# Prologue schedule around the first tile's post-mixer phase: placement of the dequantisation steps and of the GpSimd reciprocal-root steps

A Trainium2 kernel in raw Bass, reviewed for correctness before it was run.

## The reference

~~~python
import numpy as np
import jax
import jax.numpy as jnp
def _softmax(x, axis=-1):
    return jax.nn.softmax(x, axis=axis)
def _gelu(x):
    return jax.nn.gelu(x, approximate=True)
def _silu(x):
    return jax.nn.silu(x)
def _sigmoid(x):
    return jax.nn.sigmoid(x)
def _layernorm(x, axis=-1, eps=1e-05):
    m = jnp.mean(x, axis=axis, keepdims=True)
    v = jnp.var(x, axis=axis, keepdims=True)
    return (x - m) / jnp.sqrt(v + eps)
def _scatter_add(tgt, idx, src, axis=0):
    return tgt.at[idx].add(src)
def _segment_sum(src, seg, n):
    return jax.ops.segment_sum(src, seg, n)
kernel_name = 'mk_adaln_d1_jaxref_r4_ca555a'
def setup_inputs(seed: int=0):
    np.random.seed(seed)
    _w = jnp.asarray
    def _L0_attn_setup():
        import jax, jax.numpy as jnp
        import numpy as np
        B, T, D, R = (8, 512, 512, 4)
        key = jax.random.key(seed)
        ks = jax.random.split(key, 9)
        u = jax.random.normal(ks[0], (B, T, D), dtype=jnp.float32)
        a = 3.0 + 0.2 * jax.random.uniform(ks[1], (D,), dtype=jnp.float32)
        b = 0.02 * jax.random.normal(ks[2], (D,), dtype=jnp.float32)
        c = 0.02 * jax.random.normal(ks[3], (D,), dtype=jnp.float32)
        d = 0.02 * jax.random.normal(ks[4], (D,), dtype=jnp.float32)
        gate_w = jax.random.normal(ks[5], (D, D), dtype=jnp.float32) / np.float32(np.sqrt(D))
        gate_b = jnp.zeros((D,), dtype=jnp.float32)
        d_lr_u = 0.02 * jax.random.normal(ks[6], (D, R), dtype=jnp.float32)
        d_lr_v = 0.02 * jax.random.normal(ks[7], (R, D), dtype=jnp.float32)
        return {'u': u, 'a': a, 'b': b, 'c': c, 'd': d, 'gate_w': gate_w, 'gate_b': gate_b, 'd_lr_u': d_lr_u, 'd_lr_v': d_lr_v}
    _L0_attn_in = _L0_attn_setup()
    def _L0_ffn_setup():
        import jax, jax.numpy as jnp
        import numpy as np
        _FP4_LUT = jnp.array([0.0, 0.5, 1.0, 1.5, 2.0, 3.0, 4.0, 6.0, -0.0, -0.5, -1.0, -1.5, -2.0, -3.0, -4.0, -6.0], dtype=jnp.float32)
        GROUP_SIZE = 128
        EPS = 1e-06
        def _dequant_fp4(packed_i32, scales_f16, group_size):
            out_f, in_p = packed_i32.shape
            w = packed_i32.astype(jnp.uint32)
            shifts = jnp.arange(8, dtype=jnp.uint32) * 4
            nib = w[:, :, None] >> shifts & jnp.uint32(15)
            vals = _FP4_LUT[nib.astype(jnp.int32)].reshape(out_f, in_p * 8)
            s = scales_f16.astype(jnp.float32).T
            s_full = jnp.repeat(s, group_size, axis=1)
            return vals * s_full
        key = jax.random.key(seed)
        k1, k2, k3, k4, k5 = jax.random.split(key, 5)
        B, S, H, I = (4, 512, 512, 1408)
        x = jax.random.normal(k1, (B, S, H), dtype=jnp.float32)
        gate_up_packed = jax.random.randint(k2, (2 * I, H // 8), 0, 2147483647, dtype=jnp.int32)
        gate_up_scales = jax.random.uniform(k3, (H // GROUP_SIZE, 2 * I), dtype=jnp.float32).astype(jnp.float16)
        down_packed = jax.random.randint(k4, (H, I // 8), 0, 2147483647, dtype=jnp.int32)
        down_scales = jax.random.uniform(k5, (I // GROUP_SIZE, H), dtype=jnp.float32).astype(jnp.float16)
        return {'x': x, 'gate_up_packed': gate_up_packed, 'gate_up_scales': gate_up_scales, 'down_packed': down_packed, 'down_scales': down_scales}
    _L0_ffn_in = _L0_ffn_setup()
    _L0_c = _w((lambda *s: np.random.randn(*s).astype(np.float32) * 0.05)(4, 512))
    _L0_wmod = _w((lambda *s: np.random.randn(*s).astype(np.float32) * 0.05)(512, 6 * 512) * 512 ** (-0.5))
    _d = {'L0_attn_u': _L0_attn_in['u'], 'L0_attn_a': _L0_attn_in['a'], 'L0_attn_b': _L0_attn_in['b'], 'L0_attn_c': _L0_attn_in['c'], 'L0_attn_d': _L0_attn_in['d'], 'L0_attn_gate_w': _L0_attn_in['gate_w'], 'L0_attn_gate_b': _L0_attn_in['gate_b'], 'L0_attn_d_lr_u': _L0_attn_in['d_lr_u'], 'L0_attn_d_lr_v': _L0_attn_in['d_lr_v'], 'L0_ffn_gate_up_packed': _L0_ffn_in['gate_up_packed'], 'L0_ffn_gate_up_scales': _L0_ffn_in['gate_up_scales'], 'L0_ffn_down_packed': _L0_ffn_in['down_packed'], 'L0_ffn_down_scales': _L0_ffn_in['down_scales'], 'L0_c': _L0_c, 'L0_wmod': _L0_wmod}
    _x0 = _d['L0_attn_u']
    _d['L0_attn_u'] = jax.random.normal(jax.random.fold_in(jax.random.key(seed), 1), (4, 2048, 512), dtype=_x0.dtype)
    del _x0
    return _d
def reference(L0_attn_u, L0_attn_a, L0_attn_b, L0_attn_c, L0_attn_d, L0_attn_gate_w, L0_attn_gate_b, L0_attn_d_lr_u, L0_attn_d_lr_v, L0_ffn_gate_up_packed, L0_ffn_gate_up_scales, L0_ffn_down_packed, L0_ffn_down_scales, L0_c, L0_wmod):
    def _L0_attn_ref(u, a, b, c, d, gate_w, gate_b, d_lr_u, d_lr_v):
        import jax, jax.numpy as jnp
        import numpy as np
        B, T, D, R = (8, 512, 512, 4)
        Bs, Ts, Ds = u.shape
        rank = d_lr_u.shape[1]
        g = jax.nn.sigmoid(jnp.einsum('btd,ed->bte', u, gate_w) + gate_b)
        u_g = u * g
        aa = jnp.tanh(a)
        u_mean = jnp.mean(u_g, axis=1, keepdims=True)
        d_lr = u_mean @ d_lr_u @ d_lr_v / max(1.0, float(rank))
        d_eff = d + d_lr
        G = jnp.cumprod(jnp.broadcast_to(aa, (Ts, Ds)), axis=0)
        bu = b * u_g
        G_safe = G.at[0].set(jnp.maximum(G[0], 1e-06))
        z = bu / G_safe
        s = G * jnp.cumsum(z, axis=1)
        y = c * s + d_eff * u_g
        return y
    def _L0_ffn_ref(x, gate_up_packed, gate_up_scales, down_packed, down_scales):
        import jax, jax.numpy as jnp
        import numpy as np
        _FP4_LUT = jnp.array([0.0, 0.5, 1.0, 1.5, 2.0, 3.0, 4.0, 6.0, -0.0, -0.5, -1.0, -1.5, -2.0, -3.0, -4.0, -6.0], dtype=jnp.float32)
        GROUP_SIZE = 128
        EPS = 1e-06
        def _dequant_fp4(packed_i32, scales_f16, group_size):
            out_f, in_p = packed_i32.shape
            w = packed_i32.astype(jnp.uint32)
            shifts = jnp.arange(8, dtype=jnp.uint32) * 4
            nib = w[:, :, None] >> shifts & jnp.uint32(15)
            vals = _FP4_LUT[nib.astype(jnp.int32)].reshape(out_f, in_p * 8)
            s = scales_f16.astype(jnp.float32).T
            s_full = jnp.repeat(s, group_size, axis=1)
            return vals * s_full
        I = gate_up_packed.shape[0] // 2
        w_gu = _dequant_fp4(gate_up_packed, gate_up_scales, GROUP_SIZE)
        w_down = _dequant_fp4(down_packed, down_scales, GROUP_SIZE)
        gate_up = jnp.einsum('bsh,oh->bso', x, w_gu)
        gate, up = (gate_up[..., :I], gate_up[..., I:])
        h = jax.nn.silu(gate) * up
        y = jnp.einsum('bsi,hi->bsh', h, w_down)
        rms = jnp.sqrt(jnp.mean(y * y, axis=-1, keepdims=True) + EPS)
        return y / rms
    x = L0_attn_u
    mod = (_silu(L0_c) @ L0_wmod).reshape(L0_c.shape[0], 6, 1, -1)
    sa, ca, ga, sb, cb, gb = (mod[:, 0], mod[:, 1], mod[:, 2], mod[:, 3], mod[:, 4], mod[:, 5])
    ga = (2 * (ga >= 0) - 1) * jnp.maximum(jnp.abs(ga), 0.25)
    gb = (2 * (gb >= 0) - 1) * jnp.maximum(jnp.abs(gb), 0.25)
    h = _layernorm(x, axis=-1) * (1 + ca) + sa
    x = x + ga * _L0_attn_ref(h, L0_attn_a, L0_attn_b, L0_attn_c, L0_attn_d, L0_attn_gate_w, L0_attn_gate_b, L0_attn_d_lr_u, L0_attn_d_lr_v)
    h = _layernorm(x, axis=-1) * (1 + cb) + sb
    x = x + gb * _L0_ffn_ref(h, L0_ffn_gate_up_packed, L0_ffn_gate_up_scales, L0_ffn_down_packed, L0_ffn_down_scales)
    return x
_drawn_inputs = setup_inputs
def setup_inputs(seed=0):
    import zlib
    import numpy as np
    out = dict(_drawn_inputs(seed))
    spreads = {'L0_attn_gate_b': (0.0, 2.0)}
    factors = {'L0_attn_a': 8.0,
     'L0_attn_b': 8.0,
     'L0_attn_c': 8.0,
     'L0_attn_d': 8.0,
     'L0_attn_gate_w': 8.0,
     'L0_attn_d_lr_u': 64.0,
     'L0_attn_d_lr_v': 64.0}
    for name, (base, spread) in spreads.items():
        noise = np.random.default_rng([zlib.crc32(name.encode()), seed]).standard_normal(out[name].shape)
        drawn = base * np.exp(spread * noise) if base else spread * noise
        out[name] = jnp.asarray(drawn.astype(out[name].dtype))
    for name, factor in factors.items():
        out[name] = (out[name] * factor).astype(out[name].dtype)
    return out
~~~

## The kernel before

This version passed the check below.

Parts that the change does not touch are left out, as marked.

~~~python
import numpy as np
import concourse.bass as bass
from concourse import mybir
from contextlib import ExitStack
F32 = mybir.dt.float32
F32R = mybir.dt.float32r
F16 = mybir.dt.float16
I32 = mybir.dt.int32
ALU = mybir.AluOpType
ACT = mybir.ActivationFunctionType
P = 128
def adaln_block_kernel(nc, u, a, b, c, d, gate_w, gate_b, d_lr_u, d_lr_v,
                       gu_packed, gu_scales, dn_packed, dn_scales, cond, wmod, out):
    NB, T, D = u.shape
    HID = gu_packed.shape[0] // 2
    RANK = d_lr_u.shape[1]
    NMOD = wmod.shape[1] // D
    TOK = 512
    NSUB = TOK // P
    TPB = T // TOK
    DC = D // P
    NCH = HID // P
    WPG = P // 8
    SHIFT_UP = 2.0 ** 14
    LN_EPS = 1e-5
    RMS_EPS = 1e-6
    SA, CA, GA, SB, CB, GB = range(6)
    xv = u.rearrange("b (j s p) d -> (b j) s p d", p=P, s=NSUB)
    ov = out.rearrange("b (j s p) d -> (b j) s p d", p=P, s=NSUB)
    ug_dram = nc.dram_tensor("ug_scratch", [NB * TPB, P, DC, TOK], F32).ap()
    xn_dram = nc.dram_tensor("xnew_scratch", [NB * TPB, NSUB, P, D], F32).ap()
    gb_dram = nc.dram_tensor("gb_scratch", [NB, D], F32).ap()
    with ExitStack() as ctx:
        def sb(name, shape, dt, scope=ctx):
            return scope.enter_context(nc.sbuf_tensor(name, shape, dt))
        def pb(name):
            return ctx.enter_context(nc.psum_tensor(name, [P, 512], F32))
        def sem(name):
            return ctx.enter_context(nc.semaphore(name))
        W1 = sb("gu_w1", [P, DC, 2 * HID], F32R)
        W2 = sb("gu_w2", [P, DC, 2 * HID], F32R)
        WG = sb("gate_wT", [P, DC, D], F32)
# ... lines 43 to 63 left out
        rsP = sb("rsP", [P, 2, 2], F32)
        ssq = sb("ssq", [P, NSUB], F32)
        rms = sb("rms", [P, NSUB, 2], F32)
        consts = sb("consts", [P, 3], F32)
        k_pow = consts[:, 0:1]
# ... lines 69 to 95 left out
        S = sb("silu_up", [P, 2, TOK], F32)
# ... lines 97 to 104 left out
        ups = pb("up_ps")
        yps = [pb(f"y_ps{s}") for s in range(NSUB)]
        dq_banks = [ups] + yps[0:2]
        xT_banks = yps[2:4]
        NDQ = len(dq_banks)
        modps = gps
        S_ = {n: sem(n) for n in """
            cond_in vec_in lr_in gw_in gpk_in dpk_in ident_ok const_ok
            csig_ok silu_ok cT_mm cT_ok mod_mm mod_row modt_mm modt_ok mod_fix gb_saved
            gw_mm gw_ok gw_dve vec_tanh vec_fix
            dq_mm dq_top dq_nib dq_raw dq_w1 dq_w2
            a_stat a_mv a_eps a_rstd a_norm xT_mm hT_ok modA_ok gate_mm gate_sig ug_done
            um_done lr_mm lr_prod lr_sum d_eff d_tmp coef_ok
            p_first p_scan carry_ok p_mul yT_ok yT_mm x_new p_stat p_mv p_eps p_rstd p_norm hT2_mm modP_ok x_next
            x1_ok x2_ok g_mm u_mm sig_ok gs_ok h_ok h1_ok h2_ok d_mm
            y_mm sq_ok rms_a rms_ok y_used out_ok gb_in
        """.split()}
        wm_in = [sem(f"wm_in{i}") for i in range(2)]
        scl_in = [sem(f"scl_in{i}") for i in range(2)]
        xa_in = [sem(f"xa_in{i}") for i in range(2)]
        xab_in = [sem(f"xab_in{i}") for i in range(2)]
        xb_in = [sem(f"xb_in{i}") for i in range(2)]
        fin_in = [sem(f"fin_in{i}") for i in range(NSUB)]
        ug_out = [sem(f"ug_out{i}") for i in range(2)]
        ug_in = sem("ug_in")
        xn_out = [sem(f"xn_out{i}") for i in range(2)]
        y_out = [sem(f"y_out{i}") for i in range(NSUB)]
        START = 1
        STARTED = {"dve": [S_[k] for k in ("gs_ok", "h_ok", "y_used")],
                   "pool": [S_[k] for k in ("out_ok", "h2_ok")],
                   "pe": [S_[k] for k in ("y_mm", "d_mm")], "sp": y_out, "act": [S_["sq_ok"]]}
        def early_tile(m):
            return isinstance(m, int) and m < TPB
        def rows_of(m, s):
            return (xa_b if early_tile(m) and s >= 2 else xa)[:, s % 2, :]
        def hT_of(m):
            return chan_b if early_tile(m) and m % 2 else chan
        def rows_in(eng, m, s):
            if early_tile(m):
                eng.wait_ge((xab_in if s >= 2 else xa_in)[s % 2], 16 * m + 16)
            else:
                eng.wait_ge(xa_in[s % 2], 32 * m - 16 * TPB + 16 * (s // 2) + 16)
        GROUPS = [("gu", g, 1) for g in range(DC)] + [("dn", c_, min(4, NCH - c_)) for c_ in range(0, NCH, 4)]
        FIXES = 4
        UNITS = []
        for gi, (kind, c0, nc_) in enumerate(GROUPS):
            if kind == "gu":
                UNITS += [(gi, o, min(4, 2 * NCH - o), kind, c0, P * o) for o in range(0, 2 * NCH, 4)]
            else:
                UNITS += [(gi, c_, DC, kind, c0 + c_, 0) for c_ in range(nc_)]
        NU = len(UNITS)
        GROUP_END = [sum(1 for x in UNITS if x[0] <= gi) for gi in range(len(GROUPS))]
        def dq_blocks(uu):
            gi, b0, nb_, kind, ch, col = UNITS[uu]
            n_ = GROUPS[gi][2]
            v = nib[:, :].bitcast(F16)
            for i in range(nb_):
                blk = b0 + i if kind == "gu" else i * n_ + b0
                yield v[:, 2 * P * blk + 1:2 * P * (blk + 1):2]
        def dq_dst(uu, which):
            gi, b0, nb_, kind, ch, col = UNITS[uu]
            w = (W1, W2) if kind == "gu" else (V1, V2)
            return w[which][:, ch, col:col + P * nb_]
        MODS = [CA, SA, GA, GB, CB, SB]
        PROLOGUE = []
        todo = list(range(NU))
        def some(n_, may_unpack=True):
            steps = []
            while todo and len(steps) < n_:
                first = todo[0] == 0 or UNITS[todo[0]][0] != UNITS[todo[0] - 1][0]
                if first and ("unpack", UNITS[todo[0]][0]) not in PROLOGUE + steps:
                    if not may_unpack:
                        break
                    steps.append(("unpack", UNITS[todo[0]][0]))
                else:
                    steps.append(("dq", todo.pop(0)))
            return steps
        MOD_STEPS = {0: [("mod", 2)], 1: [("fix", 2), ("modT", 2)], 2: [("mod", 3)], 3: [("fix", 3), ("mod", 4)],
                     4: [("modT", 4), ("mod", 5)], 5: [("modT", 5)]}
        PROLOGUE += [("xT", 0, s) for s in range(NSUB)] + some(2)
        for m in range(TPB):
            for e in range(DC):
                if m + 1 < TPB and m:
                    PROLOGUE += [("xT", m + 1, e)]
                PROLOGUE += some(1)
                if m == 0 and e == 0:
                    PROLOGUE += [("norm", 1, 0)]
                if m == 0 and e == 2:
                    PROLOGUE += [("norm", 1, 1)]
                if e == 0 and 1 < m + 1 < TPB:
                    PROLOGUE += [("norm", m + 1, 1)]
                if e == DC - 1 and m + 2 < TPB:
                    PROLOGUE += [("norm", m + 2, 0)]
                PROLOGUE += [("gate", m, e)] + MOD_STEPS.get(DC * m + e, [])
                if m == 0:
                    PROLOGUE += [("xT", 1, e)]
                PROLOGUE += some(1, may_unpack=False)
        PROLOGUE += [("sum", 0)] + some(2) + [("deff", 0)]
        for e in range(DC):
            PROLOGUE += [("scan", e)] + some(1)
        PROLOGUE += [("yT", 0), ("yT", 1), ("yT", 2), ("hT2", 0), ("yT", 3), ("hT2", 1)] + some(1)
        PROLOGUE += [("hT2", 2), ("hT2", 3)] + some(NU)
        MOD_T = [0, 1] + [x[1] for x in PROLOGUE if x[0] == "modT"]
        A_ORDER = [("xT", 0), ("xT", 1), ("xT", 2), ("xT", 3), ("gate", 0), ("gate", 1), ("gate", 2), ("gate", 3)]
        P_ORDER = [("yT", 0), ("yT", 1), ("yT", 2), ("hT2", 0), ("yT", 3), ("hT2", 1), ("hT2", 2), ("hT2", 3)]
        def freed(eng, piece, m, r, bt):
            kind, s = piece
            if kind == "xT":
                eng.wait_ge(S_["hT_ok"], 4 * m + s + 1)
            elif kind == "gate":
                eng.wait_ge(S_["gate_sig"], 4 * m + s + 1)
            elif kind == "lr":
                eng.wait_ge(S_["lr_prod"], bt + 1)
            elif kind == "yT":
                eng.wait_ge(S_["x_new"], 4 * r + s + 1)
            else:
                eng.wait_ge(S_["x_next"], 4 * r + s + 1)
        class Banks:
            def __init__(self, banks=bank):
                self.hist, self.banks = [], banks
            def take(self, eng, piece, m=None, r=None, bt=None):
                if len(self.hist) >= 2:
                    freed(eng, *self.hist[-2])
                if piece[0] == "lr":
                    self.hist[-2] = (piece, m, r, bt)
                    return self.banks[0]
                self.hist.append((piece, m, r, bt))
                return self.banks[(len(self.hist) - 1) % 2]
        def bank_of(piece, j, with_a):
            order = {"xT": A_ORDER, "gate": A_ORDER, "lr": [piece]}.get(piece[0], P_ORDER)
            return bank[order.index(piece) % 2]
        block = ctx.enter_context(nc.Block())
        @block.sync
        def _(sp):
            for first in STARTED["sp"]:
                sp.sem_inc(first, START)
            wmv = wmod.rearrange("(k p) (i d) -> i p k d", p=P, d=D)
            def load_mod(t):
                if t >= 2:
                    sp.wait_ge(S_["mod_mm"], t - 1)
                sp.dma_start(wm[:, t % 2, :, :], wmv[MODS[t]]).then_inc(wm_in[t % 2], 16)
            def load_scales(gi):
                kind, c0, n_ = GROUPS[gi]
                if gi >= 2:
                    sp.wait_ge(S_["dq_raw"], GROUP_END[gi - 2])
                if kind == "gu":
                    src, size = gu_scales[c0:c0 + 1, :], 2 * HID
                else:
                    src, size = dn_scales[c0:c0 + n_, :].rearrange("g o -> (g o)").unsqueeze(0), n_ * D
                sp.dma_start(scl[:, gi % 2, 0:size], src.broadcast_to([P, size])).then_inc(scl_in[gi % 2], 16)
            def load_x_attn(m, s):
                if early_tile(m):
                    if m:
                        sp.wait_ge(S_["xT_mm"], 4 * m + s - 3)
                    arrived = xab_in if s >= 2 else xa_in
                else:
                    sp.wait_ge(S_["xT_mm"], 4 * m + s - 1)
                    arrived = xa_in
                sp.dma_start(rows_of(m, s), xv[m, s, :, :]).then_inc(arrived[s % 2], 16)
            sp.dma_start(crow, cond).then_inc(S_["cond_in"], 16)
            load_mod(0)
            load_mod(1)
            for s in range(NSUB):
                load_x_attn(0, s)
            sp.dma_start(gwr[:, :, :], gate_w.rearrange("(c p) d -> p c d", p=P)).then_inc(S_["gw_in"], 16)
            gsrc = gu_packed.rearrange("(c w j) k -> j w c k", w=WPG, j=8)
            for j in range(8):
                sp.dma_start(gpk[WPG * j:WPG * (j + 1), :, :], gsrc[j]).then_inc(S_["gpk_in"], 16)
            load_scales(0)
            with nc.allow_non_contiguous_dma(reason="small vectors by channel"):
                for i, v in enumerate((a, b, c, d, gate_b)):
                    sp.dma_start(vec[:, i, :], v.rearrange("(c p) -> p c", p=P)).then_inc(S_["vec_in"], 16)
                for c_ in range(DC):
                    sp.dma_start(lrv[:, c_, :], d_lr_v[:, P * c_:P * (c_ + 1)].rearrange("r p -> p r")
                                 ).then_inc(S_["lr_in"], 16)
            load_scales(1)
            load_mod(2)
            sp.dma_start(lru[:, :, :], d_lr_u.rearrange("(c p) r -> p c r", p=P)).then_inc(S_["lr_in"], 16)
            sp.dma_start(dpk[:, :, :], dn_packed.rearrange("(c p) k -> p c k", p=P)).then_inc(S_["dpk_in"], 16)
            def store_ug(m, e):
                sp.wait_ge(S_["ug_done"], 4 * m + e + 1)
                sp.dma_start(ug_dram[m, :, e, :], ugo[:, e % 2, :]).then_inc(ug_out[e % 2], 16)
            def load_ug(r, m):
                if m is not None:
                    sp.wait_ge(S_["ug_done"], 4 * m + 4)
                else:
                    sp.wait_ge(S_["x2_ok"], 4 * r)
                for k in range(2):
                    sp.wait_ge(ug_out[k], 32 * r + 32)
                sp.dma_start(chan[:, :, :], ug_dram[r, :, :, :]).then_inc(ug_in, 16)
            def load_x_prep(r, s, first):
                if s < 2:
# ... lines 297 to 317 left out
            def store_out(n, s):
                sp.wait_ge(S_["out_ok"], START + 4 * n + s + 1)
                sp.dma_start(ov[n, s, :, :], fin[s]).then_inc(y_out[s], 16)
            def prep(r, m, first=False):
                load_ug(r, m)
                load_x_prep(r, 0, first)
                load_x_prep(r, 1, first)
                for s in range(NSUB):
                    store_x_new(r, s)
                    if s < 2:
                        load_x_prep(r, s + 2, first)
            for item in PROLOGUE:
                kind, q = item[0], item[1]
                if kind == "xT" and q < TPB - 1:
                    load_x_attn(q + 1, item[2])
                if kind == "mod" and q < NMOD - 1:
                    load_mod(q + 1)
# ... lines 335 to 337 left out
                if kind == "gate":
                    store_ug(q, item[2])
                    if q == TPB - 1 and item[2] == 0:
                        load_ug(0, TPB - 2)
                if kind == "dq" and UNITS[q][1] == 0 and UNITS[q][0] + 1 < len(GROUPS) and UNITS[q][0] >= 1:
                    load_scales(UNITS[q][0] + 1)
                if kind == "sum":
                    load_x_prep(0, 0, True)
                    load_x_prep(0, 1, True)
            for s in range(NSUB):
                store_x_new(0, s)
                if s < 2:
                    load_x_prep(0, s + 2, True)
            def step(n, j, with_a, with_p):
                m, r = n + TPB, n + 1
                if j == 0:
                    if not isinstance(n, int) or n > 0:
                        sp.wait_ge(S_["out_ok"], START + 4 * n)
                    sp.wait_ge(S_["dq_w2"], NU)
                    sp.wait_ge(S_["gb_saved"], 16)
                    bt = n // TPB if isinstance(n, int) else (n_batch[0])
                    sp.dma_start(gbB[:, :], gb_dram[bt:bt + 1, :].broadcast_to([P, D]) if isinstance(bt, int)
                                 else gb_dram[bass.ds(bt, 1), :].broadcast_to([P, D])).then_inc(S_["gb_in"], 16)
                if with_a:
                    for s in range(NSUB):
                        load_x_attn(m, s)
                        if s == 1 and j:
                            for s_out in range(NSUB):
                                store_out(n - 1, s_out)
                    for e in range(DC):
                        store_ug(m, e)
                if with_p:
                    prep(r, m if with_a else None, first=False)
                for s in range(NSUB):
                    load_x_final(n, s, r if with_p else None)
                if not with_a or j == TPB - 1:
                    for s in range(NSUB):
                        store_out(n, s)
            n_batch = [None]
            with sp.Fori(0, NB - 1) as bt:
                n_batch[0] = bt
                for j in range(TPB):
                    step(TPB * bt + j, j, True, True)
            for j in range(TPB):
                step(TPB * (NB - 1) + j, j, False, j < TPB - 1)
            for s in range(NSUB):
                sp.wait_ge(y_out[s], START + 16 * NB * TPB)
            sp.wait_ge(S_["gb_saved"], 16)
            for k in range(2):
                sp.wait_ge(xn_out[k], 32 * NB * TPB)
                sp.wait_ge(ug_out[k], 32 * NB * TPB)
        @block.gpsimd
        def _(pool):
            for first in STARTED["pool"]:
                pool.sem_inc(first, START)
            nc.gpsimd.memset(ident[:, :], 0.0).then_inc(S_["const_ok"], 1)
            nc.gpsimd.memset(k_pow[:, :], -0.5).then_inc(S_["const_ok"], 1)
            nc.gpsimd.memset(k_eps[:, 0:1], LN_EPS).then_inc(S_["const_ok"], 1)
            nc.gpsimd.memset(k_eps[:, 1:2], RMS_EPS * SHIFT_UP ** -2).then_inc(S_["const_ok"], 1)
            pool.wait_ge(S_["const_ok"], 4)
            nc.gpsimd.affine_select(out=ident[:, :], in_=ident[:, :], compare_op=ALU.not_equal, fill=1.0,
                                    base=0, pattern=[[-1, P]], channel_multiplier=1).then_inc(S_["ident_ok"], 1)
            pool.wait_ge(S_["ident_ok"], 1)
            nc.gpsimd.tensor_copy(ident16[:, :], ident[:, :]).then_inc(S_["ident_ok"], 1)
            def rstd(mv, rs, s, got, mid, done, idx):
                pool.wait_ge(S_[got], idx + 1)
                nc.gpsimd.tensor_tensor(rs[:, s % 2, 0:1], mv[:, s % 2, 1:2], k_eps[:, 0:1],
                                        ALU.add).then_inc(S_[mid], 1)
                pool.wait_ge(S_[mid], idx + 1)
                nc.gpsimd.tensor_tensor(rs[:, s % 2, 1:2], rs[:, s % 2, 0:1], k_pow[:, :],
                                        ALU.pow).then_inc(S_[done], 1)
            def rstd_a(m, s):
                rstd(mvA, rsA, s, "a_mv", "a_eps", "a_rstd", 4 * m + s)
            def rstd_p(r, s):
                rstd(mvP, rsP, s, "p_mv", "p_eps", "p_rstd", 4 * r + s)
            def final(n):
                for s in range(NSUB):
                    pool.wait_ge(S_["sq_ok"], START + 4 * n + s + 1)
                    nc.gpsimd.tensor_tensor(rms[:, s, 0:1], ssq[:, s:s + 1], k_eps[:, 1:2],
                                            ALU.add).then_inc(S_["rms_a"], 1)
                    pool.wait_ge(S_["rms_a"], 4 * n + s + 1)
                    nc.gpsimd.tensor_tensor(rms[:, s, 1:2], rms[:, s, 0:1], k_pow[:, :],
                                            ALU.pow).then_inc(S_["rms_ok"], 1)
            def dq_low(uu):
                pool.wait_ge(S_["dq_w1"], uu + 1)
                nc.gpsimd.tensor_tensor(dq_dst(uu, 1), raw[:, uu % 2, 0:P * UNITS[uu][2]], dq_dst(uu, 0).bitcast(F32),
                                        ALU.subtract).then_inc(S_["dq_w2"], 1)
            def chunk_h2(n, i):
                q = NCH * n + i
                pool.wait_ge(S_["h1_ok"], q + 1)
                nc.gpsimd.tensor_tensor(H2[:, i % 2, :], S[:, i % 2, :], H1[:, i % 2, :].bitcast(F32),
                                        ALU.subtract).then_inc(S_["h2_ok"], 1)
            for s in range(NSUB):
                rstd_a(0, s)
            for item in PROLOGUE:
                kind, q = item[0], item[1]
                if kind == "norm":
                    rstd_a(q, 2 * item[2])
                    rstd_a(q, 2 * item[2] + 1)
                if kind == "dq":
                    dq_low(q)
                if kind == "yT":
                    rstd_p(0, q)
            def step(n, j, with_a, with_p):
                for i in range(NCH):
                    if with_a and i in (0, 1):
                        rstd_a(n + TPB, 2 * i)
                        rstd_a(n + TPB, 2 * i + 1)
                    chunk_h2(n, i)
                    if with_a and i == 0 and j:
                        add_out(n - 1, NSUB - 1)
                    if with_p:
                        for s in {7: (0, 1), 8: (2,), 9: (3,)}.get(i, ()):
                            rstd_p(n + 1, s)
                final(n)
                for s in range(NSUB if not with_a or j == TPB - 1 else NSUB - 1):
                    add_out(n, s)
            def add_out(n, s):
                pool.wait_ge(fin_in[s], 16 * n + 16)
                pool.wait_ge(S_["y_used"], START + 4 * n + s + 1)
                nc.gpsimd.tensor_tensor(fin[s], yo[s], fin[s], ALU.add).then_inc(S_["out_ok"], 1)
            with pool.Fori(0, NB - 1) as bt:
                for j in range(TPB):
                    step(TPB * bt + j, j, True, True)
            for j in range(TPB):
                step(TPB * (NB - 1) + j, j, False, j < TPB - 1)
        @block.scalar
        def _(act):
            for first in STARTED["act"]:
                act.sem_inc(first, START)
            def batch_cols(dst, rows, bt, done):
                for i, row in enumerate(rows):
                    src = modT[:, bass.ds(bt, 1), row, :] if not isinstance(bt, int) else modT[:, bt:bt + 1, row, :]
                    ins = nc.scalar.activation(dst[:, i:i + 1, :], src, ACT.Copy)
                ins.then_inc(S_[done], 1)
                act.wait_ge(S_[done], bt + 1)
            def x_evac(m, s, j, first_piece_wait):
                if j == 0 and s == 0:
                    batch_cols(modA, (SA, CA), bt_of(m), "modA_ok")
                act.wait_ge(S_["xT_mm"], 4 * m + s + 1)
                if s == 0 and first_piece_wait is not None:
                    act.wait_ge(S_["x2_ok"], first_piece_wait)
                if s == 0 and early_tile(m) and m >= 2:
                    act.wait_ge(S_["ug_done"], 4 * m - 4)
                src = xT_banks[s % 2] if early_tile(m) else bank_of(("xT", s), j, True)
                for c_ in range(DC):
                    ins = nc.scalar.activation(hT_of(m)[:, c_, P * s:P * (s + 1)], src[:, P * c_:P * (c_ + 1)],
                                               ACT.Identity, bias=modA[:, 0, c_:c_ + 1], scale=modA[:, 1, c_:c_ + 1])
                ins.then_inc(S_["hT_ok"], 1)
            def gate_sig(m, e):
                act.wait_ge(S_["gate_mm"], 4 * m + e + 1)
                if e < 2:
                    if isinstance(m, int):
                        if m:
                            act.wait_ge(S_["ug_done"], 4 * m + e - 1)
                    else:
                        act.wait_ge(y_out[2 + e], START + 16 * (m - TPB))
                        act.wait_ge(S_["hT2_mm"], 4 * (m - TPB) + 4)
                else:
                    act.wait_ge(S_["ug_done"], 4 * m + e - 1)
                nc.scalar.activation(two[:, e % 2, :], bank_of(("gate", e), 0, True)[:, :], ACT.Sigmoid,
                                     bias=vec[:, 4, e:e + 1]).then_inc(S_["gate_sig"], 1)
            def h_evac(r, s, j_r, ffn_before):
                if j_r == 0 and s == 0:
                    batch_cols(modP, (SB, CB), bt_of(r), "modP_ok")
                act.wait_ge(S_["hT2_mm"], 4 * r + s + 1)
                src = bank_of(("hT2", s), 0, True)
                for c_ in range(DC):
                    ins = nc.scalar.activation(chan[:, c_, P * s:P * (s + 1)], src[:, P * c_:P * (c_ + 1)],
                                               ACT.Identity, bias=modP[:, 0, c_:c_ + 1], scale=modP[:, 1, c_:c_ + 1])
                ins.then_inc(S_["x_next"], 1)
            def split_x(r, c_, ffn_before):
                if c_ == 0:
                    act.wait_ge(S_["x_next"], 4 * r + 4)
                    if ffn_before:
                        act.wait_ge(S_["u_mm"], NCH * r)
                nc.scalar.activation(X1[:, c_, :], chan[:, c_, :], ACT.Copy).then_inc(S_["x1_ok"], 1)
            def chunk_sig(n, i):
                q = NCH * n + i
                act.wait_ge(S_["g_mm"], q + 1)
                act.wait_ge(S_["h2_ok"], START + (q - 1 if i else q))
                if i == 1:
                    act.wait_ge(S_["sq_ok"], START + 4 * n)
                nc.scalar.activation(S[:, i % 2, :], gps[:, :], ACT.Sigmoid, scale=SHIFT_UP).then_inc(S_["sig_ok"], 1)
            def chunk_h1(n, i):
                q = NCH * n + i
                act.wait_ge(S_["h_ok"], START + q + 1)
                if i == 0:
                    act.wait_ge(S_["y_mm"], START + 4 * n)
                else:
                    act.wait_ge(S_["d_mm"], START + (NCH - 1) * n + i - 1)
                nc.scalar.activation(H1[:, i % 2, :], S[:, i % 2, :], ACT.Copy).then_inc(S_["h1_ok"], 1)
            def final(n):
                act.wait_ge(S_["h2_ok"], START + NCH * n + NCH - 1)
                for s in range(NSUB):
                    act.wait_ge(S_["y_mm"], START + 4 * n + s + 1)
                    if s:
# ... lines 535 to 577 left out
            act.wait_ge(S_["modt_ok"], 2)
            for item in PROLOGUE:
                kind, q = item[0], item[1]
                if kind == "xT":
                    x_evac(q, item[2], q, None)
                elif kind == "gate":
                    gate_sig(q, item[2])
                elif kind == "dq":
                    dq(q)
                elif kind == "mod":
                    mod(q)
                elif kind == "modT":
                    mod_T(q)
                elif kind == "hT2":
                    if q == 0:
                        act.wait_ge(S_["modt_ok"], len(MOD_T))
                    h_evac(0, q, 0, False)
            act.wait_ge(S_["dq_w2"], NU)
            for c_ in range(DC):
                split_x(0, c_, False)
            def step(n, j, with_a, with_p):
                m, r = n + TPB, n + 1
# ... lines 600 to 620 left out
            for j in range(TPB):
                step(TPB * (NB - 1) + j, j, False, j < TPB - 1)
        @block.vector
        def _(dve):
# ... lines 625 to 662 left out
            def new_coef(bt):
# ... lines 664 to 677 left out
                nc.vector.tensor_tensor(coef[:, 1, :], deff[:, :], ga, ALU.mult).then_inc(S_["coef_ok"], 1)
            def scan(r, e, j):
                k = 4 * r + e
                if e == 0:
# ... lines 682 to 717 left out
            def add_x(r, s, after=None):
# ... lines 719 to 721 left out
                if after is not None:
                    dve.wait_ge(S_["p_stat"], 4 * r + after + 1)
                nc.vector.tensor_tensor(xb[:, s % 2, :], bank_of(("yT", s), 0, True)[:, :], xb[:, s % 2, :],
                                        ALU.add).then_inc(S_["x_new"], 1)
                if after is not None:
# ... lines 727 to 842 left out
            cur["which"] = "p"
            for item in PROLOGUE:
                kind, q = item[0], item[1]
                if kind == "norm":
                    norm_rows(q, item[2])
                elif kind == "gate":
                    gated(q, item[2], q)
                elif kind == "unpack":
                    dq_unpack(q)
# ... lines 852 to 857 left out
                elif kind == "deff":
                    dve.wait_ge(S_["modt_ok"], len(MOD_T))
                    new_coef(0)
                elif kind == "scan":
                    scan(0, q, 0)
                elif kind == "yT":
                    if q == 2:
                        norm_p(0, 0, after=1)
                    if q == 3:
                        norm_p(0, 1, after=2)
                    add_x(0, q, after={1: 0}.get(q))
                elif item == ("hT2", 1):
                    norm_p(0, 2, after=3)
                    norm_p(0, 3)
            for c_ in range(DC):
                split_x(0, c_)
            def step(n, j, bt, with_a, with_p):
                m, r = n + TPB, n + 1
                cur["bt_p"] = bt + 1 if j == TPB - 1 else bt
                for i in range(NCH):
                    if i == 0 and j:
                        chunk_h(n, i, between=lambda: final(n - 1, bt, (NSUB - 1,)))
                    else:
                        chunk_h(n, i)
# ... lines 882 to 891 left out
                    if with_p:
                        turns = {5: (0,), 6: (1, 2, 3)} if j == TPB - 1 else {5: (0, 1), 6: (2, 3)}
                        for e in turns.get(i, ()):
                            scan(r, e, (j + 1) % TPB)
                        if i == 7:
                            add_x(r, 0)
# ... lines 898 to 906 left out
                if with_p:
                    for c_ in range(DC):
                        split_x(r, c_)
                final(n, bt, range(NSUB if j == TPB - 1 else NSUB - 1))
            with dve.Fori(0, NB - 1) as bt:
                for j in range(TPB):
                    step(TPB * bt + j, j, bt, True, True)
            for j in range(TPB):
                step(TPB * (NB - 1) + j, j, NB - 1, False, j < TPB - 1)
        @block.tensor
        def _(pe):
# ... lines 918 to 939 left out
            def y_T(bk, r, s):
                dst = bk.take(pe, ("yT", s), r=r)
                pe.wait_ge(S_["yT_ok"], 4 * r + 4)
                for e in range(DC):
                    ins = nc.tensor.transpose(dst[:, P * e:P * (e + 1)], chan[:, e, P * s:P * (s + 1)], ident[:, :])
                ins.then_inc(S_["yT_mm"], 1)
            def h_T(bk, r, s):
                dst = bk.take(pe, ("hT2", s), r=r)
                pe.wait_ge(S_["p_norm"], 4 * r + s + 1)
                for c_ in range(DC):
                    ins = nc.tensor.transpose(dst[:, P * c_:P * (c_ + 1)], two[:, s % 2, P * c_:P * (c_ + 1)], ident[:, :])
                ins.then_inc(S_["hT2_mm"], 1)
            def piece(bk, p, n, bt):
# ... lines 953 to 957 left out
                elif kind == "lr":
                    low_rank(bk, bt + 1)
                elif kind == "yT":
                    y_T(bk, n + 1, s)
                else:
                    h_T(bk, n + 1, s)
            def project(dst, col, n, first, done):
                for k in range(DC):
                    if first:
                        pe.wait_ge(S_["x1_ok"], 4 * n + k + 1)
                    for w in (W1, W2):
                        nc.tensor.matmul(dst[:, :], w[:, k, col:col + P], X1[:, k, :],
                                         start=(k == 0 and w is W1), stop=False)
                for k in range(DC):
                    if first:
                        pe.wait_ge(S_["x2_ok"], 4 * n + k + 1)
                    ins = nc.tensor.matmul(dst[:, :], W1[:, k, col:col + P], X2[:, k, :],
                                           start=False, stop=(k == DC - 1))
                ins.then_inc(S_[done], 1)
            def down(n, i):
                q = NCH * n + i
                pe.wait_ge(S_["h1_ok"], q + 1)
                if i == 0:
                    pe.wait_ge(S_["y_used"], START + 4 * n)
                for s in range(NSUB):
                    for v in (V1, V2):
                        nc.tensor.matmul(yps[s][:, :], H1[:, i % 2, P * s:P * (s + 1)], v[:, i, :],
                                         start=(i == 0 and v is V1), stop=False)
                pe.wait_ge(S_["h2_ok"], START + q + 1)
                for s in range(NSUB):
                    ins = nc.tensor.matmul(yps[s][:, :], H2[:, i % 2, P * s:P * (s + 1)], V1[:, i, :],
                                           start=False, stop=(i == NCH - 1))
                    if i == NCH - 1:
                        ins.then_inc(S_["y_mm"], 1)
# ... lines 992 to 1042 left out
            bk, bk_xT = Banks(), Banks(xT_banks)
            for item in PROLOGUE:
                kind, q = item[0], item[1]
                if kind == "xT":
                    attn_T(bk_xT, q, item[2])
                elif kind == "gate":
                    gate(bk, q, item[2])
                elif kind == "dq":
                    dq(q)
# ... lines 1052 to 1055 left out
                elif kind == "deff":
                    pe.wait_ge(S_["lr_in"], 16 * (1 + DC))
                    low_rank(bk, 0)
                elif kind == "yT":
                    y_T(bk, 0, q)
                elif kind == "hT2":
                    h_T(bk, 0, q)
            pe.wait_ge(S_["dq_w2"], NU)
            SLOT = {1: [("xT", 0), ("xT", 1)], 2: [("xT", 2), ("xT", 3)], 3: [("gate", 0), ("gate", 1)],
                    4: [("gate", 2), ("gate", 3)], 5: [("lr", 0)],
                    7: [("yT", 0), ("yT", 1)], 8: [("yT", 2), ("hT2", 0)], 9: [("yT", 3), ("hT2", 1)],
                    10: [("hT2", 2), ("hT2", 3)]}
            def wanted(p, j, with_a, with_p):
                kind = p[0]
# ... lines 1070 to 1089 left out
            with pe.Fori(0, NB - 1) as bt:
                bk.hist = [(("hT2", 2), None, TPB * bt, None), (("hT2", 3), None, TPB * bt, None)]
                for j in range(TPB):
                    step(bk, TPB * bt + j, j, bt, True, True)
            bk = Banks()
            bk.hist = [(("hT2", 2), None, TPB * (NB - 1), None), (("hT2", 3), None, TPB * (NB - 1), None)]
            for j in range(TPB):
                step(bk, TPB * (NB - 1) + j, j, NB - 1, False, j < TPB - 1)
_INS = ['L0_attn_u', 'L0_attn_a', 'L0_attn_b', 'L0_attn_c', 'L0_attn_d', 'L0_attn_gate_w', 'L0_attn_gate_b',
        'L0_attn_d_lr_u', 'L0_attn_d_lr_v', 'L0_ffn_gate_up_packed', 'L0_ffn_gate_up_scales',
        'L0_ffn_down_packed', 'L0_ffn_down_scales', 'L0_c', 'L0_wmod']
def kernel(**inputs):
# ... lines 1102 to 1104 left out
    from concourse.bass_utils import run_bass_kernel_spmd as _run
    nc = _bacc.Bacc("TRN2", target_bir_lowering=False, num_devices=1)
    arrays, args = {}, []
    for name in _INS:
        a = _np.ascontiguousarray(inputs[name])
        arrays[f"in_{name}_dram"] = a
        args.append(nc.dram_tensor(f"in_{name}_dram", a.shape, _mybir.dt.from_np(a.dtype), kind="ExternalInput").ap())
    shape = tuple(inputs['L0_attn_u'].shape)
    args.append(nc.dram_tensor("out_0_dram", shape, _mybir.dt.from_np(_np.dtype('float32')), kind="ExternalOutput").ap())
# ... lines 1114 to 1117 left out
~~~

## The change

The prologue interleaves weight dequantisation with the first tile's scan, transposes and second layernorm. This version keeps the nibble unpack off the Vector engine while the scans run. The remaining unpack and dequantisation steps go into the gaps between the `yT` and `hT2` pieces, where engines would otherwise wait on each other. On GpSimd, `rstd_p` for a row block moves one item later, next to where its statistics become ready, so the queue does not stall early.

~~~diff
--- before.py
+++ after.py
@@ -200,11 +200,11 @@
                     PROLOGUE += [("xT", 1, e)]
                 PROLOGUE += some(1, may_unpack=False)
         PROLOGUE += [("sum", 0)] + some(2) + [("deff", 0)]
         for e in range(DC):
-            PROLOGUE += [("scan", e)] + some(1)
-        PROLOGUE += [("yT", 0), ("yT", 1), ("yT", 2), ("hT2", 0), ("yT", 3), ("hT2", 1)] + some(1)
-        PROLOGUE += [("hT2", 2), ("hT2", 3)] + some(NU)
+            PROLOGUE += [("scan", e)] + some(1, may_unpack=False)
+        PROLOGUE += [("yT", 0), ("yT", 1)] + some(1) + [("yT", 2)] + some(1) + [("hT2", 0), ("yT", 3)]
+        PROLOGUE += some(2) + [("hT2", 1)] + some(1) + [("hT2", 2)] + some(1) + [("hT2", 3)] + some(2 * NU)
         MOD_T = [0, 1] + [x[1] for x in PROLOGUE if x[0] == "modT"]
         A_ORDER = [("xT", 0), ("xT", 1), ("xT", 2), ("xT", 3), ("gate", 0), ("gate", 1), ("gate", 2), ("gate", 3)]
         P_ORDER = [("yT", 0), ("yT", 1), ("yT", 2), ("hT2", 0), ("yT", 3), ("hT2", 1), ("hT2", 2), ("hT2", 3)]
         def freed(eng, piece, m, r, bt):
@@ -435,10 +435,12 @@
                     rstd_a(q, 2 * item[2])
                     rstd_a(q, 2 * item[2] + 1)
                 if kind == "dq":
                     dq_low(q)
-                if kind == "yT":
-                    rstd_p(0, q)
+                if kind == "yT" and q:
+                    rstd_p(0, q - 1)
+                if item == ("hT2", 1):
+                    rstd_p(0, NSUB - 1)
             def step(n, j, with_a, with_p):
                 for i in range(NCH):
                     if with_a and i in (0, 1):
                         rstd_a(n + TPB, 2 * i)
~~~

## The check

The check is the build for the chip, then a run in the instruction-level simulator with its race detector on. The run must end, and the outputs must be finite and agree with the reference within bounds. The ways it can end:

A. it passes
B. a data race: two accesses to the same memory (SBUF, PSUM or DRAM) that nothing orders, a PSUM bank conflict among them
C. a semaphore race: a wait that different increments can meet, or an increment or clear that is not ordered with a wait and can change what the wait sees
D. deadlock or hang: instructions wait on each other for ever, whether the build finds the cycle, the simulator stops, or the run times out
E. NaN or inf turns up in an output or on the way
F. wrong values: finite, but they differ from the reference by more than the check allows
G. a read of memory that was never written or still holds another tile's data, or an access out of bounds
H. the build refuses the kernel: no space, an operand or instruction that the hardware rules do not allow, or a check of the builder such as low-precision accumulation
I. the chip stops the program with an error

## The review, before the run

**Schedule, with numbers.** `HID` = 1408, so `NCH` = 11. Each `gu` group has 6 units and the `dn` groups have 4, 4 and 3. `NU` = 35 and `GROUP_END` = 6, 12, 18, 24, 28, 32, 35.

The opening `some(2)` gives unpack 0 and dq 0. The 16 gate slots end with unpack 4 and dq 24. The `sum` line takes dq 25 and 26. The first scan takes dq 27. Unit 28 opens group 5, so the other three scans get nothing under `may_unpack=False`.

**Least trusted place: two `some()` calls in one `PROLOGUE +=`.** `some` avoids repeating an unpack by testing `("unpack", ...) not in PROLOGUE + steps`. `PROLOGUE` is extended only after the whole right-hand side has been evaluated. The old code had one `some` call per statement. The new line is:

`PROLOGUE += [("yT", 0), ("yT", 1)] + some(1) + [("yT", 2)] + some(1) + [("hT2", 0), ("yT", 3)]`

- The first `some(1)` finds unit 28 at the head and returns `("unpack", 5)`; its budget is then spent.
- The second `some(1)` sees an unchanged `PROLOGUE` and an empty `steps`. It returns `("unpack", 5)` again instead of dq 28.

The list becomes yT0, yT1, unpack 5, yT2, unpack 5, hT2 0, yT3, dq 28, dq 29, hT2 1, dq 30, hT2 2, dq 31, hT2 3, unpack 6, dq 32 to 34. The next line is safe: unpack 5 is already recorded, and unpack 6 and dq 32 come from one call.

**Consequence on `nib`.** The Vector engine runs `dq_unpack(q)` for every such item, so it writes group 5 twice. `dq_blocks` reads `nib[:, :]` with no slot index, so there is one buffer. The body of `dq_unpack` and the PE's `dq` are not shown. The other semaphores count by index, so PE's wait for group 5 is presumably `dq_nib` at the group-5 count, which the first unpack already meets.

Between the two unpacks, PE's path to dq 28 is held only by `p_norm` >= 1 (hT2 0) and by `x_new` >= 3 (the bank for yT3). The Vector engine produces both in its yT 2 item, before the second unpack. Nothing makes PE wait for that second write, so the transposes of dq 28 read `nib` while the Vector engine rewrites it.

**Counts afterwards.** The extra increment stays in `dq_top` and `dq_nib`. Group 6's wait is met by the duplicate. PE can then start dq 32 without waiting for unpack 6, a second unordered write and read that would also give wrong down weights. Inside the repeated unpack, a wait on `dq_top` is likewise already satisfied, so a dependent Vector operation would lose its ordering.

All increments come from one in-order engine and waits are `>=`. This makes neither an ambiguous semaphore wait nor a hang.

**Checked and found safe.**
- GpSimd order: `rstd_p(0, 0..2)` sits at yT 1 to 3 and `rstd_p(0, 3)` at hT2 1. That gives four calls in index order, so `p_eps` and `p_rstd` counts hold.
- No visible cycle through GpSimd: `dq_low(28)` and `dq_low(29)` precede `rstd_p(0, 3)`. They need `dq_w1`, which does not need the last norm.
- PE bank rotation: yT and hT2 keep their relative order, so `Banks.hist` and `bank_of` still agree. Dequantisation uses `ups` and `yps[0:2]`, separate from `bank`.
- SP: `load_scales(6)` is issued once, at dq 28, and waits for `dq_raw` >= 28. Dq 27 reaches that without any yT work.
- Every unit 0 to 34 is emitted once, so `dq_w2` still reaches `NU`. `some(2 * NU)` only drains the tail.

The detector should report the `nib` conflict before the output comparison matters.

A 4%, B 79%, C 5%, D 3%, E 1%, F 6%, G 1%, H 1%, I 0%.

Forecast: B.

## The result

The version failed with a data race.

~~~text
RaceCondition: Single-core race (core 0)
READ(nib) without proper synchronization with prior op WRITE(nib) which is DVE instruction #195, but this READ is only synchronized with DVE instructions through #193.
Prior Instruction I-3918 : DVE TensorScalarPtr wait:S[dq_mm]>=28 out=[dt.int32@nib_set:[[2816, 128], [128, 16], [1, 16]]] in=[dt.int32@dn_words_set+64:[[704, 128], [176, 4], [1, 64]], 28, 3] op0=AluOpType.logical_shift_left reverse0=False op1=AluOpType.arith_shift_right reverse1=False apply_transpose=False is_tensor_scalar_addr=False is_scalar_tensor_tensor=False is_tensor_tensor_scan=False negate_second_output=False 
Current Instruction I-6186 :  PE Matmult wait:S[dq_nib]>=6 out=[dt.float16@y_ps0_set:[[1024, 128], [1, 128]]] in=[dt.float16@ident16_set:[[128, 128], [1, 128]], dt.float16@nib_set+1:[[5632, 128], [2, 128]]] start_tensor_calc=True stop_tensor_calc=True is_transpose=True tile_size=(128, 128) tile_position=(0, 0) 
~~~

## The repair

A later version passed the same check. Against the failing version:

~~~diff
--- before.py
+++ after.py
@@ -161,26 +161,27 @@
             for i in range(nb_):
                 blk = b0 + i if kind == "gu" else i * n_ + b0
                 yield v[:, 2 * P * blk + 1:2 * P * (blk + 1):2]
         def dq_dst(uu, which):
             gi, b0, nb_, kind, ch, col = UNITS[uu]
             w = (W1, W2) if kind == "gu" else (V1, V2)
             return w[which][:, ch, col:col + P * nb_]
         MODS = [CA, SA, GA, GB, CB, SB]
         PROLOGUE = []
-        todo = list(range(NU))
+        todo, unpacked = list(range(NU)), set()
         def some(n_, may_unpack=True):
             steps = []
             while todo and len(steps) < n_:
                 first = todo[0] == 0 or UNITS[todo[0]][0] != UNITS[todo[0] - 1][0]
-                if first and ("unpack", UNITS[todo[0]][0]) not in PROLOGUE + steps:
+                if first and UNITS[todo[0]][0] not in unpacked:
                     if not may_unpack:
                         break
+                    unpacked.add(UNITS[todo[0]][0])
                     steps.append(("unpack", UNITS[todo[0]][0]))
                 else:
                     steps.append(("dq", todo.pop(0)))
             return steps
         MOD_STEPS = {0: [("mod", 2)], 1: [("fix", 2), ("modT", 2)], 2: [("mod", 3)], 3: [("fix", 3), ("mod", 4)],
                      4: [("modT", 4), ("mod", 5)], 5: [("modT", 5)]}
         PROLOGUE += [("xT", 0, s) for s in range(NSUB)] + some(2)
         for m in range(TPB):
             for e in range(DC):
~~~

## Which parts matter

Each of these was run through the same check:

- only the part of the repair at lines 170 to 170 (from `todo = list(range(NU))`) of the failing version: failed with a data race, as before

## Why

**The fault.** `some` decides whether a group still needs unpacking by looking in a list that its caller has not yet extended:

`if first and ("unpack", UNITS[todo[0]][0]) not in PROLOGUE + steps:`

The changed schedule calls `some` twice in one statement:

`PROLOGUE += [("yT", 0), ("yT", 1)] + some(1) + [("yT", 2)] + some(1) + [("hT2", 0), ("yT", 3)]`

Python evaluates the whole right-hand side before `PROLOGUE` grows. At this point unit 28, the first of group 5, heads `todo`.

- The first `some(1)` returns `("unpack", 5)` and its budget is spent.
- The second `some(1)` sees the old `PROLOGUE` and an empty `steps`, so it returns `("unpack", 5)` again.

Every earlier statement had at most one `some` call, so the test had always been sufficient.

**How the message arises.** Both reported instructions can be tied to group 5.

- The write reads `dn_words_set+64`. Group 5 starts at chunk 4, and 4 × `WPG` = 64. Its wait `S[dq_mm]>=28` equals `GROUP_END[4]`, so it was met once units 0 to 27 were done. It holds back neither copy of unpack 5 from unit 28.
- The read waits for `S[dq_nib]>=6`, the count after groups 0 to 5 are unpacked once each. Its source `nib_set+1` is block 0 of `dq_blocks`, which is the first block of unit 28. Its output `y_ps0_set` is `dq_banks[1]`, and 28 mod 3 is 1.

The order on the Vector engine is unpack 5, yT 2, unpack 5. The first copy brings `dq_nib` to 6, so PE's wait is met. PE's other visible waits before dq 28 reach only the yT 2 item, through `p_norm` and `x_new`. The second copy then writes the single `nib` buffer with nothing ordering it against PE's reads. Hence the message that the read is "only synchronized with DVE instructions through #193" while the write is #195.

By the same count the second copy raises `dq_nib` to 7. That would let dq 32 start before unpack 6 (not run; the tool stopped at the first conflict).

**The repair.** Three lines work together: the set made in `todo, unpacked = list(range(NU)), set()`, the test `if first and UNITS[todo[0]][0] not in unpacked:`, and `unpacked.add(UNITS[todo[0]][0])`. The record is now made inside the call, when the step is chosen, so the second `some(1)` returns dq 28. Each group is unpacked once, and each `dq_nib` count again means one group. This removes the extra write, so it is a cure and not a silencing of the check.

The run of the first line alone failed as before, because it only creates a set that nothing consults. The test and the add were not run apart. From the code, the test without the add would hand out unpack 0 again and again and never a dq step, and the add without the test would change nothing.

The repair leaves the rest of the earlier change in place, and that version passed. So neither the moved `rstd_p` calls nor `may_unpack=False` on the scans is a fault by itself, although the latter is what leaves unit 28 at the head of `todo` for the statement with two calls. Splitting this statement and the next one, so that each `some` call had its own `PROLOGUE +=`, should also work (not run).

**Not settled.** The bodies of `dq_unpack` and PE's `dq` are left out, so which instruction is #193 or #194 is unknown. No run shows what the output values would have been.

## On a chip

It would probably do harm: by the Trainium skill's page "Trainium Architecture — The Big Picture", engines run their own streams and synchronise only through semaphores, so PE could read `nib` while the Vector engine rewrites it. The rewrite is not harmless even though its data are the same, because the reported shift left by 28 and arithmetic shift right by 3 leaves copies of a negative nibble's sign in the fp16 exponent bits until a later operation clears them; that operation lies in left-out lines. This is reasoned from the message's operands and that page, and no chip run is shown.

## The review in hindsight

The review was right in letter and cause. The deciding step was to run `some` as Python would and to notice that "`PROLOGUE` is extended only after the whole right-hand side has been evaluated", with two calls in that right-hand side. Listing the resulting items made the second `("unpack", 5)` visible.

It then asked which semaphore could hold PE back. It found that `dq_nib` at group 5's count was already met by the first copy, and that `p_norm` and `x_new` reach only the yT 2 item. The tool's `S[dq_nib]>=6`, and its note that the read was ordered only through an earlier Vector instruction, match this.

One small flaw: "All increments come from one in-order engine" is stated as fact although the increments of `dq_top` and `dq_nib` are in left-out lines. The remarks on `dq_top` and on the early start of dq 32 remain untested.

## What to carry to other kernels

When a schedule is built by a helper that consults the list being built, check whether two calls now fall in one expression, since the list is not updated between them. Expand the generated list by hand and confirm that every producer step appears exactly once. With a repeated producer the first copy already meets the consumer's `>=` wait, so the wait can pass while the buffer is being written again, and the counting semaphore is one ahead afterwards. State that prevents repeats belongs inside the helper, recorded when the step is chosen.
